# A change to a kernel

A Trainium2 kernel in raw Bass. Each change is traced through the code before it is run; then its result is given, and at the end why.

## The inputs

From the reference program:

~~~python
kernel_name = 'mk_decoder_postln_d2_seqx_r8_f597c8'
~~~

The reference program's inputs, by name, type and shape:

~~~text
x: float32 [32, 128, 128]
ctx_1024: float32 [32, 128, 128]
L0_attn_Wq: float32 [128, 2048]
L0_attn_Wk: float32 [128, 2048]
L0_attn_Wv: float32 [128, 2048]
L0_attn_Wo: float32 [2048, 128]
L0_attn_omega: float32 [16, 32]
L0_attn_mu_raw: float32 [16]
L0_attn_sigma_raw: float32 [16]
L0_attn_eta_raw: float32 [16]
L0_attn_gamma_raw: float32 [16]
L0_attn_tau: float32 [16]
L0_attn_nu_raw: float32 [16]
L0_xattn_igate_w: float32 [8, 384]
L0_xattn_igate_b: float32 [8]
L0_xattn_fgate_w: float32 [8, 384]
L0_xattn_fgate_b: float32 [8]
L0_xattn_ln_scale: float32 [128]
L0_ffn_gate_w: float32 [128, 8]
L0_ffn_gate_b: float32 [8]
L0_ffn_sh_w1: float32 [128, 512]
L0_ffn_sh_b1: float32 [512]
L0_ffn_sh_w2: float32 [512, 128]
L0_ffn_sh_b2: float32 [128]
L0_ffn_ew1: float32 [8, 128, 512]
L0_ffn_eb1: float32 [8, 512]
L0_ffn_ew2: float32 [8, 512, 128]
L0_ffn_eb2: float32 [8, 128]
L1_attn_Wqt: float32 [128, 32]
L1_attn_Wkt: float32 [128, 32]
L1_attn_Wqs: float32 [128, 96]
L1_attn_Wks: float32 [128, 96]
L1_attn_Wv: float32 [128, 128]
L1_attn_Wout: float32 [128, 128]
L1_attn_bout: float32 [128]
L1_attn_w_sigma: float32 [1]
L1_xattn_W: float32 [128, 256]
L1_xattn_b: float32 [128]
L1_ffn_gate_w: float32 [8, 128]
L1_ffn_lb_bias: float32 [8]
L1_ffn_expert_gate_w: float32 [8, 64, 128]
L1_ffn_expert_up_w: float32 [8, 64, 128]
L1_ffn_expert_down_w: float32 [8, 128, 64]
L1_ffn_shared_gate_w: float32 [128, 128]
L1_ffn_shared_up_w: float32 [128, 128]
L1_ffn_shared_down_w: float32 [128, 128]
~~~

## The kernel

This version passes the check below. Parts that the changes do not touch are left out, as marked.

~~~python
import math
from contextlib import ExitStack
import concourse.bass as bass
from concourse import mybir
B, N, D = 32, 128, 128
GB = 4
G = B // GB
W = GB * N
H0, DH0 = 16, 64
H1, DH1 = 8, 16
E0, I0 = 8, 512
CH = I0 // 128
E0S = E0 + 1
H2, DH2 = 16, 8
H2T = H2 // 4
E1, I1 = 8, 64
PAIRS = E1 * I1 // 128
BLK = PAIRS + 1
NEG = -1.0e30
LNS = 6
def decoder(nc, a, out, x5_scratch, x5T_scratch):
    fp32 = mybir.dt.float32
    ALU = mybir.AluOpType
    ACT = mybir.ActivationFunctionType
    X = mybir.AxisListType.X
    with ExitStack() as ctx:
        def sb(name, *shape):
            return ctx.enter_context(nc.sbuf_tensor(name, list(shape), fp32))
        def sem(name):
            return ctx.enter_context(nc.semaphore(name))
        bank = [ctx.enter_context(nc.psum_tensor(f"bank{i}", [128, W], fp32)) for i in range(8)]
        def rows(ap, d=D):
            return ap[:, 0:GB * d].rearrange("p (b d) -> p b d", b=GB)
        work = sb("work", 128, 24 * W)
        wk = [work[:, i * W:(i + 1) * W] for i in range(24)]
        streamed = ("x_row", "x_T", "ctx_row", "ctx_T")
        phase2 = ("w_g1", "w_u1", "w_d1", "sel2")
        res = {name: sb("sb_" + name, *a[name].shape) for name in a
               if name not in streamed + phase2 + ("dist", "tramp", "wvT0", "wo0")}
        res["dist"], res["tramp"] = wk[0][:, 0:N], wk[0][:, N:2 * N]
        res["wvT0"], res["wo0"] = (work[:, i * W:(i + 4) * W].rearrange("p (h d) -> p h d", h=H0) for i in (4, 8))
        late, at = {}, 10 * W
        for name in phase2:
            shape = a[name].shape
            size = shape[1] * shape[2]
            late[name] = work[0:shape[0], at:at + size].rearrange("p (k n) -> p k n", k=shape[1])
            at += size
        ident, dist, mask_ij, mask_ji, tramp, cols = (res[k] for k in
# ... lines 49 to 53 left out
        cosT, sinT, dec, dec_inv, wgt, bias_t = (sb(n, 128, H0, N) for n in
                                                 ("cosT", "sinT", "dec", "dec_inv", "wgt", "bias_t"))
        vo = sb("vo", 128, H0, D)
        par = res["par"]
        p_abs = sb("p_abs", 128, 4 * H0)
        p_sp = sb("p_sp", 128, 4 * H0)
        p_sig = sb("p_sig", 128, H0 + 1)
        p_col = sb("p_col", 128, 6, H0)
        q_scale = sb("q_scale", 128, 1)
        x_row, x_T, ctx_T = sb("x_row", 128, GB, D), sb("x_T", 128, W), sb("ctx_T", 128, W)
        v1 = sb("v1", 128, GB, H1, DH1 + 1)
        act_row = [sb(f"act_row{i}", 128, GB, D) for i in range(2)]
        act_T = sb("act_T", 128, W)
        resid = rows(wk[21])
# ... lines 68 to 73 left out
        gate = [wk[6 + i][0:8, :] for i in range(6)] + [sb("gate_ones", 8, W)]
# ... lines 75 to 81 left out
        csum, cbc = sb("csum", 128, GB), rows(wk[11])
        sel = sb("sel", 128, GB, E1)
        logit1, sel1 = sb("logit1", 128, G, GB, E1), sb("sel1", 128, G, GB, E1)
        router_sum = sb("router_sum", 128, 2, E1)
        wmean = sb("wmean", 8, 4)
        selT = wk[7][0:8, :]
        loaded, tables, par_a, par_v = sem("loaded"), sem("tables"), sem("par_a"), sem("par_v")
        in_x, in_ctx = sem("in_x"), sem("in_ctx")
        chain_v, chain_a = sem("chain_v"), sem("chain_a")
        q_proj, k_proj, v_proj = sem("q_proj"), sem("k_proj"), sem("v_proj")
        q_parts, k_parts, qk_rot = sem("q_parts"), sem("k_parts"), sem("qk_rot")
        squares, norms, norms_sb, diag_done = sem("squares"), sem("norms"), sem("norms_sb"), sem("diag_done")
        v_sb, score, maha, log_done = sem("v_sb"), sem("score"), sem("maha"), sem("log_done")
# ... lines 95 to 101 left out
        gate_max, gate_tot = sem("gate_max"), sem("gate_tot")
        mx_bc, arg_done, dmat, ctx_masked, qk1, c_done, num = (sem(n) for n in (
            "mx_bc", "arg_done", "dmat", "ctx_masked", "qk1", "c_done", "num"))
# ... lines 105 to 107 left out
        qkv2, q2_sb, kv2_sb, k2_masked, s2, z2, p2, pT2, pT2_sb, o2 = (sem(n) for n in (
            "qkv2", "q2_sb", "kv2_sb", "k2_masked", "s2", "z2", "p2", "pT2", "pT2_sb", "o2"))
# ... lines 110 to 112 left out
        tot, sums_done, in2, selT_ps, selT_sb = (sem(n) for n in ("tot", "sums_done", "in2", "selT_ps", "selT_sb"))
        gup, silu, h_done, y4, f_stats, f_rstd, f_out, out_done = (sem(n) for n in (
            "gup", "silu", "h_done", "y4", "f_stats", "f_rstd", "f_out", "out_done"))
        block = ctx.enter_context(nc.Block())
        @block.sync
        def _(sp):
            for name in res:
                sp.dma_start(res[name][:], a[name]).then_inc(loaded, 16)
            sp.sem_inc(stored, 16)
            sp.sem_inc(out_done, 16)
            with sp.Fori(0, G) as g:
                def src(name):
                    v = a[name]
                    return v[bass.ds(g, 1)].rearrange("g p n -> (g p) n")
                sp.wait_ge(stored, g * 32 + 16)
                sp.wait_ge(ln_out, g * LNS + 1)
                sp.dma_start(ctx_T[:], src("ctx_T")).then_inc(in_ctx, 16)
                sp.dma_start(wk[23][:], src("ctx_row")).then_inc(in_ctx, 16)
                sp.wait_ge(act_T_sb, g * 5 + 5)
                sp.dma_start(x5_scratch[bass.ds(g, 1)].rearrange("g p n -> (g p) n"),
                             act_row[0][:].rearrange("p b d -> p (b d)")).then_inc(stored, 16)
                sp.dma_start(x5T_scratch[bass.ds(g, 1)].rearrange("g p n -> (g p) n"),
                             act_T[:]).then_inc(stored, 16)
            sp.wait_ge(stored, G * 32 + 16)
            sp.wait_ge(f_out, 1)
            for name in phase2:
                sp.dma_start(late[name], a[name]).then_inc(in2, 16)
            with sp.Fori(0, G) as g:
                sp.wait_ge(f_out, g + 1)
                sp.wait_ge(out_done, g * 16 + 16)
                sp.dma_start(x_row[:].rearrange("p b d -> p (b d)"),
                             x5_scratch[bass.ds(g, 1)].rearrange("g p n -> (g p) n")).then_inc(in2, 16)
                sp.dma_start(x_T[:], x5T_scratch[bass.ds(g, 1)].rearrange("g p n -> (g p) n")).then_inc(in2, 16)
                sp.wait_ge(f_out, g + 2)
                sp.dma_start(out[bass.ds(g, 1)].rearrange("g b t d -> t (g b) d"),
                             act_row[0][:]).then_inc(out_done, 16)
            sp.wait_ge(out_done, 16 * G + 16)
        @block.vector
        def _(dve):
            v = nc.vector
            count = [0]
            def link(ins):
                count[0] += 1
                ins.then_inc(chain_v, 1)
                dve.wait_ge(chain_v, count[0])
            def restart():
                dve.sem_clear(chain_v)
                count[0] = 0
            restart()
            dve.wait_ge(loaded, 16 * len(res))
            v.scalar_tensor_tensor(p_abs[:], par[:, 0:64], -1.0, par[:, 0:64], ALU.mult, ALU.min).then_inc(par_v, 1)
            dve.wait_ge(par_a, 1)
            link(v.scalar_tensor_tensor(p_sp[:], par[:, 0:64], 0.0, p_abs[:], ALU.max, ALU.add))
            dve.wait_ge(par_a, 2)
            link(v.tensor_scalar(p_sig[:], p_sig[:], 1.0, None, ALU.add))
            link(v.reciprocal(p_sig[:], p_sig[:]))
            sig, eta, gam, nu = (p_sp[:, 16 * i:16 * i + 16] for i in range(4))
            tau = par[:, 64:80]
            mu = p_sig[:, 0:H0]
            neg_mu, coef, amp, neg_amp, base, rmu = (p_col[:, i, :] for i in range(6))
            link(v.tensor_scalar(mu, mu, 1.0e-4, None, ALU.add))
            v.tensor_scalar(neg_mu, mu, -1.0, None, ALU.mult)
            link(v.reciprocal(rmu, mu))
            link(v.scalar_tensor_tensor(amp, sig, 0.5, rmu, ALU.mult, ALU.mult))
            v.tensor_scalar(neg_amp, amp, -1.0, None, ALU.mult)
            link(v.tensor_tensor(base, eta, gam, ALU.add))
# ... lines 179 to 186 left out
            C3 = 2 * math.pi - C1 - C2
            PI = 3.1415925
            ang, turns, red = dec, dec_inv, wgt
            for h in range(H0):
                last = v.tensor_scalar(ang[:, h], tramp[:], res["freq"][:, h:h + 1], None, ALU.mult)
            link(last)
            for shift, dst in ((0.0, sinT), (0.25, cosT)):
                link(v.tensor_scalar(turns[:], ang[:], 1 / (2 * math.pi), shift, ALU.mult, ALU.add))
                link(v.tensor_scalar(turns[:], turns[:], MAGIC, None, ALU.add))
                link(v.tensor_scalar(turns[:], turns[:], -MAGIC, None, ALU.add))
                if shift:
                    dve.wait_ge(par_a, 3)
                link(v.scalar_tensor_tensor(red[:], turns[:], -C1, ang[:], ALU.mult, ALU.add))
                link(v.scalar_tensor_tensor(red[:], turns[:], -C2, red[:], ALU.mult, ALU.add))
                link(v.scalar_tensor_tensor(red[:], turns[:], -C3, red[:], ALU.mult, ALU.add))
                if shift:
                    link(v.tensor_scalar(red[:], red[:], math.pi / 2, None, ALU.add))
                v.tensor_scalar(red[:], red[:], PI, -PI, ALU.min, ALU.max).then_inc(par_v, 1)
            dve.wait_ge(par_a, 4)
            link(v.tensor_scalar(sinT[:], sinT[:], sgn, None, ALU.mult))
            for h in range(H0):
                last = v.tensor_scalar(dec[:, h], dist[:], neg_mu[:, h:h + 1], -30.0, ALU.mult, ALU.max)
            last.then_inc(par_v, 1)
            dve.wait_ge(par_a, 5)
            v.reciprocal(dec_inv[:], dec[:])
            link(v.tensor_tensor(bias_t[:], dec[:], dec[:], ALU.mult))
            for h in range(H0):
                last = v.tensor_scalar(bias_t[:, h], bias_t[:, h], neg_amp[:, h:h + 1], base[:, h:h + 1],
                                       ALU.mult, ALU.add)
            link(last)
            for h in range(H0):
                last = v.tensor_scalar(wgt[:, h], bias_t[:, h], nu[:, h:h + 1], None, ALU.mult)
            link(last)
            link(v.reciprocal(wgt[:], wgt[:]))
            link(v.scalar_tensor_tensor(wgt[:], dec[:], -2.0, wgt[:], ALU.mult, ALU.mult))
            v.memset(v1[:], 1.0).then_inc(par_v, 1)
            dve.wait_ge(par_a, 6)
            mask_b = mask_ij[:].unsqueeze(1).broadcast_to([128, H0, N])
            v.tensor_tensor(res["gate_w"][:, 1], res["gate_w"][:, 1], res["gate_w"][:, 2], ALU.add)
            v.memset(v2[:], 1.0)
            v.memset(gate[6][:], 1.0).then_inc(ln_out, 1)
            v.scalar_tensor_tensor(bias_t[:], bias_t[:], -0.5 * DH0, mask_b, ALU.mult, ALU.add).then_inc(tables, 1)
            dve.wait_ge(tables, 1)
            def norm(g, i, src, dst, stats=ln_stats, rs=ln_rstd, per=LNS, done=None):
                for b in range(GB):
                    last = v.bn_stats(st[:, b, :], src[:, b])
                link(last)
                for b in range(GB):
                    last = v.bn_aggr(mv[:, b, :], st[:, b, :])
                last.then_inc(stats, 1)
                dve.wait_ge(rs, g * per + i + 1)
                for b in range(GB):
                    last = v.tensor_scalar(dst[:, b], src[:, b], mv[:, b, 0:1], rstd[:, b:b + 1],
                                           ALU.subtract, ALU.mult)
                last.then_inc(done, 1)
            def bc(m):
                return m.unsqueeze(2).broadcast_to([128, m.shape[1], 8])
            def top2(p, oh1, oh2, m1, m2, t, r):
                rk = rank.unsqueeze(1).broadcast_to([128, m1.shape[1], 8])
                for oh, m in ((oh1, m1), (oh2, m2)):
                    q = p if oh is oh1 else t
                    link(v.tensor_reduce(m, q, X, ALU.max))
                    link(v.tensor_tensor(oh, q, bc(m), ALU.is_equal))
                    link(v.tensor_tensor(oh, oh, rk, ALU.mult))
                    link(v.tensor_reduce(r, oh, X, ALU.max))
                    link(v.tensor_tensor(oh, rk, bc(r), ALU.is_equal))
                    if oh is oh1:
                        link(v.scalar_tensor_tensor(t, oh, -4.0, p, ALU.mult, ALU.add))
            with dve.Fori(0, G) as g:
# ... lines 256 to 258 left out
                for s in range(H0 + 5):
# ... lines 260 to 277 left out
                    if 0 <= h < H0:
                        M = rows(wk[(11, 21)[h % 2]])
# ... lines 280 to 284 left out
                        link(last)
                        v.scalar_tensor_tensor(M, M, 0.0, bc_h(wgt, h), ALU.min, ALU.mult).then_inc(maha, 1)
                    h = s - 3
                    if 0 <= h < H0:
# ... lines 289 to 303 left out
                link(v.tensor_scalar(logf[:], bank[0][32:40, :], b_f, None, ALU.add))
                v.scalar_tensor_tensor(nabs[:], logf[:], -1.0, logf[:], ALU.mult, ALU.min).then_inc(gate_v, 1)
                dve.wait_ge(gate_a, g + 1)
                link(v.scalar_tensor_tensor(logf[:], logf[:], 0.0, e_g[:], ALU.min, ALU.subtract))
# ... lines 308 to 311 left out
                v.scalar_tensor_tensor(a_g[:], bank[0][0:8, :], b_i, csum_f[:], ALU.add,
                                       ALU.subtract).then_inc(gate_rows, 1)
                dve.wait_ge(gate_rows, g + 1)
                for b in range(GB):
                    c = slice(b * N, b * N + N)
                    last = v.tensor_tensor_scan(m_g[:, c], one[:, c], a_g[:, c], -3.0e38, ALU.mult, ALU.max)
                last.then_inc(gate_max, 1)
                dve.wait_ge(gate_max, g + 1)
                v.tensor_tensor(csum_f[:], csum_f[:], m_g[:], ALU.add).then_inc(gate_tot, 1)
                dve.wait_ge(gate_aT, g + 1)
                link(v.tensor_copy(aT[:].rearrange("p b h -> p (b h)"), bank[2][:, 0:GB * H1]))
                for s in range(H1 + 1):
                    if s < H1:
                        dve.wait_ge(mx_bc, g * H1 + s + 1)
                        if s >= 2:
                            dve.wait_ge(c_done, g * H1 + s - 1)
# ... lines 328 to 370 left out
                link(v.tensor_reduce(m1, pr, X, ALU.max))
                v.tensor_tensor(t, pr, bc(m1), ALU.subtract).then_inc(rt_v, 1)
                dve.wait_ge(rt_a, g + 1)
                link(v.tensor_reduce(ssum, ex, X, ALU.add))
# ... lines 375 to 399 left out
                        for b in range(GB):
                            last = v.scalar_tensor_tensor(acc[:, b], y[:, b], wexp[:, b, e - 1:e], acc[:, b],
                                                          ALU.mult, ALU.add)
                        last.then_inc(moe_acc, 1)
                    dve.wait_ge(moe_acc, g * E0S + e + 1)
                norm(g, 3, resid, act_row[0], done=ln_out)
                dve.wait_ge(qkv2, g + 1)
                v.tensor_scalar(wk[0][:], bank[0][:], q_scale[:], None, ALU.mult).then_inc(q2_sb, 1)
                for s in range(H2):
                    dve.wait_ge(s2, g * H2 + s + 1)
                    S = rows(bank[4 + s % 2])
                    link(v.tensor_reduce(negmax[:, s % 2, :], S, X, ALU.max, negate=True))
                    if s >= 3:
                        dve.wait_ge(pT2, g * H2 + s - 2)
                    v.tensor_tensor(rows(wk[4 + s % 3]), S, negmax[:, s % 2, :].unsqueeze(2)
                                    .broadcast_to([128, GB, N]), ALU.add).then_inc(z2, 1)
                dve.wait_ge(o2, g * H2 + H2)
                ov = [bank[6 + i][:, 0:2 * H2 * (DH2 + 1)].rearrange("p (b h d) -> p b h d", b=2, h=H2)
# ... lines 418 to 483 left out
        def _(act):
            count = [0]
            def link(ins):
                count[0] += 1
                ins.then_inc(chain_a, 1)
                act.wait_ge(chain_a, count[0])
            def restart():
                act.sem_clear(chain_a)
                count[0] = 0
            def fn(o, i, f, **k):
                return nc.scalar.activation(o, i, f, **k)
            restart()
            act.preload_act_table_set("natural_log_exp_and_others")
            act.wait_ge(par_v, 1)
            link(fn(p_abs[:], p_abs[:], ACT.Exp))
            fn(p_abs[:], p_abs[:], ACT.Ln, bias=1.0).then_inc(par_a, 1)
            fn(p_sig[:], par[:, 80:97], ACT.Exp, scale=-1.0).then_inc(par_a, 1)
            for i, dst in enumerate((sinT, cosT)):
                act.wait_ge(par_v, 2 + i)
                fn(dst[:], wgt[:], ACT.Sin).then_inc(par_a, 1)
            act.preload_act_table_set("natural_log_exp_and_others")
            for c in range(4):
                act.wait_ge(fold, c + 1)
                fn(vo[:, 4 * c:4 * c + 4].rearrange("p h d -> p (h d)"), bank[c][:], ACT.Copy).then_inc(fold_sb, 1)
            act.wait_ge(par_v, 4)
            fn(dec[:], dec[:], ACT.Exp).then_inc(par_a, 1)
            act.wait_ge(par_v, 5)
            fn(bias_t[:], bias_t[:], ACT.Ln).then_inc(par_a, 1)
            def norm(g, i, stats=ln_stats, rs=ln_rstd, per=LNS):
                act.wait_ge(stats, g * per + i + 1)
                link(fn(ln_t[:], mv[:, :, 1], ACT.Ln, bias=res["cols"][:, 5:6]))
                fn(rstd[:], ln_t[:], ACT.Exp, scale=-0.5).then_inc(rs, 1)
            def to_T(g, i, src_bank):
                act.wait_ge(act_tr, g * 5 + i + 1)
                fn(act_T[:], src_bank[:], ACT.Copy).then_inc(act_T_sb, 1)
            with act.Fori(0, G) as g:
                restart()
                for s in range(H0 + 7):
                    h = s - 4
                    if 0 <= h < H0:
# ... lines 524 to 526 left out
                        P = rows(wk[13 + h % 3])
# ... lines 528 to 553 left out
                    if 0 <= h < H0:
                        act.wait_ge(maha, g * H0 + h + 1)
                        fn(wk[(11, 21)[h % 2]][:], wk[(11, 21)[h % 2]][:], ACT.Ln, bias=1.0).then_inc(log_done, 1)
                norm(g, 0)
                to_T(g, 0, bank[4])
                act.wait_ge(gate_v, g + 1)
                link(fn(gate[1][:], gate[0][:], ACT.Exp))
                fn(gate[1][:], gate[1][:], ACT.Ln, bias=res["cols"][0:8, 6:7]).then_inc(gate_a, 1)
                for h in range(H1):
                    act.wait_ge(arg_done, g * H1 + h + 1)
                    fn(wk[h % 2][:], wk[h % 2][:], ACT.Exp).then_inc(dmat, 1)
                act.wait_ge(gate_T, g + 1)
                fn(eM[:].rearrange("p b h -> p (b h)"), bank[0][:, 0:GB * H1], ACT.Exp, scale=-1.0).then_inc(gate_eM, 1)
                norm(g, 1)
                norm(g, 2)
                to_T(g, 1, bank[6])
                act.wait_ge(rt_v, g + 1)
                fn(rt[4][:], rt[3][:], ACT.Exp).then_inc(rt_a, 1)
                for e in range(E0S):
                    for c in range(CH):
                        act.wait_ge(up, g * E0S * CH + e * CH + c + 1)
                        if e >= 2:
                            act.wait_ge(down, g * E0S + e - 1)
                        fn(wk[4 * (e % 2) + c][:], bank[c][:], ACT.Gelu_apprx_tanh,
                           bias=res["b_up"][:, e, c:c + 1]).then_inc(gelu, 1)
                act.preload_act_table_set("natural_log_exp_and_others")
                norm(g, 3)
                to_T(g, 2, bank[6])
                act.wait_ge(qkv2, g + 1)
                fn(wk[1][:], bank[1][:], ACT.Copy).then_inc(kv2_sb, 1)
                fn(v2[:, :, :, 0:DH2], bank[2][:].rearrange("p (b h d) -> p b h d", b=GB, h=H2),
                   ACT.Copy).then_inc(kv2_sb, 1)
                for s in range(H2 + 2):
                    if s < H2:
                        act.wait_ge(z2, g * H2 + s + 1)
                        fn(wk[4 + s % 3][:], wk[4 + s % 3][:], ACT.Exp).then_inc(p2, 1)
                    h = s - 2
                    if h >= 0:
# ... lines 592 to 601 left out
            act.wait_ge(rl_v, G)
            fn(work[:, 0:B * E1], logit1[:].rearrange("p g b e -> p (g b e)"), ACT.Exp, scale=-1.0).then_inc(rl_a, 1)
            act.wait_ge(sums_done, 1)
            with act.Fori(0, G) as g:
# ... lines 606 to 611 left out
                    fn(wk[p % 2][:], bank[p % 2][:], ACT.Silu).then_inc(silu, 1)
                act.preload_act_table_set("natural_log_exp_and_others")
                norm(g, 0, f_stats, f_rstd, 1)
        @block.gpsimd
        def _(pool):
            q = nc.gpsimd
            pool.wait_ge(loaded, 16 * len(res))
            with pool.Fori(0, G) as g:
                for name, tile in (("x_T", x_T[:]), ("x_row", x_row[:].rearrange("p b d -> p (b d)"))):
                    q.dma_start(tile, a[name][bass.ds(g, 1)].rearrange("g p n -> (g p) n")).then_inc(in_x, 16)
                for s in range(H0 + 5):
                    if s < H0:
                        pool.wait_ge(q_parts, g * H0 + s + 1)
                        if s >= 2:
                            pool.wait_ge(score, g * H0 + s - 1)
                        q.tensor_tensor(wk[4 + s % 2][:], wk[0][:], wk[1][:], ALU.add).then_inc(qk_rot, 1)
                    h = s - 1
                    if 0 <= h < H0:
                        pool.wait_ge(norms_sb, g * H0 + h + 1)
                        if h >= 2:
                            pool.wait_ge(score, g * H0 + h - 1)
                        q.tensor_tensor(rows(wk[(22, 10)[h % 2]]), ident[:].unsqueeze(1).broadcast_to([128, GB, N]),
                                        nrm[:, h % 2, 0:4].unsqueeze(2).broadcast_to([128, GB, N]),
                                        ALU.mult).then_inc(diag_done, 1)
                    if s < H0:
                        pool.wait_ge(k_parts, g * H0 + s + 1)
                        q.tensor_tensor(wk[6 + s % 2][:], wk[2][:], wk[3][:], ALU.add).then_inc(qk_rot, 1)
                    h = s - 5
                    if 0 <= h < H0:
                        pool.wait_ge(sums_inv, g * H0 + h + 1)
                        P = rows(wk[13 + h % 3])
                        q.tensor_tensor(P, P, rsum[:, h % 2, :].unsqueeze(2).broadcast_to([128, GB, N]),
                                        ALU.mult).then_inc(prob, 1)
                pool.wait_ge(in_ctx, g * 32 + 32)
                for h in range(H1):
                    if h >= 2:
                        pool.wait_ge(qk1, g * H1 + h - 1)
                    q.tensor_tensor(wk[2 + h % 2][:], ctx_T[:], head_mask1[:, h:h + 1].broadcast_to([128, W]),
                                    ALU.mult).then_inc(ctx_masked, 1)
                pool.wait_ge(ln_out, g * LNS + 4)
                q.tensor_tensor(rows(wk[10]), act_row[1][:],
                                res["b_sh"][:].unsqueeze(1).broadcast_to([128, GB, D]), ALU.add).then_inc(xb_done, 1)
                pool.wait_ge(xb_done, g * 2 + 1)
                q.tensor_tensor(rows(wk[10]), rows(wk[10]), act_row[1][:], ALU.add).then_inc(xb_done, 1)
                for h in range(H2):
                    pool.wait_ge(kv2_sb, g * 2 + 1)
                    if h >= 2:
                        pool.wait_ge(s2, g * H2 + h - 1)
                    q.tensor_tensor(wk[2 + h % 2][:], wk[1][:], head_mask2[:, h:h + 1].broadcast_to([128, W]),
                                    ALU.mult).then_inc(k2_masked, 1)
        @block.tensor
        def _(pe):
            def mm(o, l, r, start=True, stop=True):
                return nc.tensor.matmul(o, l, r, start=start, stop=stop, skip_group_check=True)
            def transposes(dst, src, sem_out):
                for b in range(GB):
                    last = nc.tensor.transpose(rows(dst)[:, b], src[:, b], ident[:])
                last.then_inc(sem_out, 1)
            pe.wait_ge(loaded, 16 * len(res))
            for c in range(4):
                for h in range(4 * c, 4 * c + 4):
                    last = mm(rows(bank[c])[:, h % 4], res["wvT0"][:, h], res["wo0"][:, h], start=h % 4 == 0)
                last.then_inc(fold, 1)
            pe.wait_ge(fold_sb, 4)
            pe.wait_ge(tables, 1)
            with pe.Fori(0, G) as g:
                pe.wait_ge(in_x, g * 32 + 32)
                for s in range(H0 + 7):
# ... lines 680 to 687 left out
                    if 0 <= h < H0:
# ... lines 689 to 691 left out
                        S = bank[4 + h % 2]
# ... lines 693 to 732 left out
                pe.wait_ge(act_T_sb, g * 5 + 1)
                mm(bank[0][0:40, :], gw[:, 0], act_T[:], start=False).then_inc(gates, 1)
                def gate_columns(dst, src, sem_out):
                    for b in range(GB):
                        last = mm(dst[:, b * H1:b * H1 + H1], src[:, b * N:b * N + N], ident[0:8, 0:8], start=b == 0)
                    last.then_inc(sem_out, 1)
# ... lines 739 to 742 left out
                for s in range(H1 + 2):
                    if s < H1:
                        if s >= 2:
                            pe.wait_ge(arg_done, g * H1 + s - 1)
                        else:
                            pe.wait_ge(gate_max, g + 1)
                        mm(bank[4 + s % 2][:], res["sel8"][:, s], gate[5][:]).then_inc(mx_bc, 1)
                        pe.wait_ge(ctx_masked, g * H1 + s + 1)
                        if s >= 2:
                            pe.wait_ge(c_done, g * H1 + s - 1)
                        for b in range(GB):
                            last = mm(rows(bank[6 + s % 2])[:, b], rows(wk[2 + s % 2])[:, b], rows(act_T)[:, b],
                                      start=b == 0)
# ... lines 756 to 772 left out
                for s in range(E0S + 1):
                    if s < E0S:
                        for c in range(CH):
                            if s > 0:
                                pe.wait_ge(gelu, g * E0S * CH + (s - 1) * CH + c + 1)
                            mm(bank[c][:], res["w_up"][:, s, c * 128:c * 128 + 128], act_T[:]).then_inc(up, 1)
                    e = s - 1
                    if e >= 0:
# ... lines 781 to 796 left out
                            last = mm(rows(bank[7])[:, b], wexpT[:, b * N:b * N + N], res["b_down"][:],
                                      start=b == 0)
                        last.then_inc(rt_bias, 1)
                pe.wait_ge(ln_out, g * LNS + 5)
                transposes(bank[6], act_row[0], act_tr)
                pe.wait_ge(act_T_sb, g * 5 + 3)
                mm(bank[0][:], res["wq2"][:], act_T[:])
                mm(bank[1][:], res["wk2"][:], act_T[:])
                for b in range(GB):
                    last = mm(rows(bank[2])[:, b], rows(act_T)[:, b], res["wv2"][:], start=b == 0)
                last.then_inc(qkv2, 1)
                pe.wait_ge(q2_sb, g + 1)
                pe.wait_ge(kv2_sb, g * 2 + 2)
                ov = [bank[6 + i][:, 0:2 * H2 * (DH2 + 1)].rearrange("p (b h d) -> p b h d", b=2, h=H2)
                      for i in range(2)]
                for s in range(H2 + 3):
                    if s < H2:
                        pe.wait_ge(k2_masked, g * H2 + s + 1)
                        if s >= 2:
# ... lines 816 to 819 left out
                        last.then_inc(s2, 1)
                    h = s - 2
                    if 0 <= h < H2:
                        pe.wait_ge(p2, g * H2 + h + 1)
                        if h >= 2:
                            pe.wait_ge(pT2_sb, g * H2 + h - 1)
                        transposes(bank[2 + h % 2], rows(wk[4 + h % 3]), pT2)
                    h = s - 3
                    if h >= 0:
                        pe.wait_ge(pT2_sb, g * H2 + h + 1)
                        for b in range(GB):
                            last = mm(ov[b // 2][:, b % 2, h, :], rows(wk[7 + h % 2])[:, b], v2[:, b, h, :],
                                      start=h == 0 and b % 2 == 0)
# ... lines 833 to 857 left out
            with pe.Fori(0, G) as g:
# ... lines 859 to 861 left out
                last.then_inc(selT_ps, 1)
                pe.wait_ge(in2, g * 32 + 32 + 16 * len(phase2))
                for s in range(BLK + 1):
                    p = s
# ... lines 866 to 883 left out
def layouts(inp):
# ... lines 885 to 887 left out
    def row_groups(x):
        return c(x.reshape(G, GB, N, D).transpose(0, 2, 1, 3).reshape(G, N, W))
    def T_groups(x):
        return c(x.reshape(G, GB, N, D).transpose(0, 3, 1, 2).reshape(G, D, W))
    def tile(v):
        return c(np.tile(v.reshape(1, -1), (128, 1)))
    def heads(w, parts):
        r = w.reshape(D, 2, H0, DH0)
        return c(np.stack([r[:, p] for p in parts], 2).reshape(D, H0, len(parts) * DH0))
    def spread(i_gate, f_gate, shape):
        r = np.zeros((40,) + shape[1:], i_gate.dtype)
        r[0:8], r[32:40] = i_gate.reshape(shape), f_gate.reshape(shape)
        return r
    i = np.arange(128)
    f32 = np.float32
    cols = np.zeros((128, 40), f32)
# ... lines 904 to 910 left out
    a = dict(
# ... lines 912 to 914 left out
        dist=np.abs(i[:, None] - i).astype(f32),
        mask_ij=np.where(i[:, None] >= i, 0, NEG).astype(f32),
        mask_ji=np.where(i[:, None] <= i, 0, NEG).astype(f32),
        tramp=c(np.tile(i.astype(f32), (128, 1))),
        cols=cols,
        par=tile(np.concatenate([f["L0_attn_" + k] for k in
                                 ("sigma_raw", "eta_raw", "gamma_raw", "nu_raw", "tau", "mu_raw")]
                                + [f["L1_attn_w_sigma"]])),
        freq=c(np.tile(f["L0_attn_omega"].T, (4, 1))),
        wq0=heads(f["L0_attn_Wq"], (0, 1)), wk0=heads(f["L0_attn_Wk"], (0, 1)),
        wvT0=c(f["L0_attn_Wv"].T.reshape(2, H0, DH0, D).transpose(0, 2, 1, 3).reshape(128, H0, D)),
        wo0=c(f["L0_attn_Wo"].reshape(2, H0, DH0, D).transpose(0, 2, 1, 3).reshape(128, H0, D)),
        gate_w=spread(f["L0_xattn_igate_w"], f["L0_xattn_fgate_w"], (H1, 3, D)).transpose(2, 1, 0).copy(),
        gate_b=spread(f["L0_xattn_igate_b"], f["L0_xattn_fgate_b"], (H1, 1)),
        ln_scale=tile(f["L0_xattn_ln_scale"]),
        sel8=c(np.broadcast_to(-1.0 * (e[:, None] == e)[:, :, None], (8, 8, 128)).astype(f32)),
        gw0=c(f["L0_ffn_gate_w"]), gate_b0=tile(f["L0_ffn_gate_b"]),
        w_up=c(np.concatenate([f["L0_ffn_sh_w1"][None], f["L0_ffn_ew1"]]).transpose(1, 0, 2)),
        b_up=c(np.concatenate([f["L0_ffn_sh_b1"][None], f["L0_ffn_eb1"]]).reshape(E0S, CH, 128).transpose(2, 0, 1)),
        w_down=c(np.concatenate([f["L0_ffn_sh_w2"][None], f["L0_ffn_ew2"]])
                 .reshape(E0S, CH, 128, D).transpose(2, 0, 1, 3)),
        b_sh=tile(f["L0_ffn_sh_b2"]), b_down=c(f["L0_ffn_eb2"]),
        wq2=c(np.concatenate([f["L1_attn_Wqt"], f["L1_attn_Wqs"]], 1)),
        wk2=c(np.concatenate([f["L1_attn_Wkt"], f["L1_attn_Wks"]], 1)),
# ... lines 939 to 951 left out
def kernel(**inputs):
# ... lines 953 to 957 left out
    aps = {k: nc.dram_tensor("in_" + k, v.shape, fp32, kind="ExternalInput").ap() for k, v in arrays.items()}
    out = nc.dram_tensor("out", (B, N, D), fp32, kind="ExternalOutput").ap()
    x5 = nc.dram_tensor("x5_scratch", (G, 128, W), fp32, kind="Internal").ap()
    x5T = nc.dram_tensor("x5T_scratch", (G, 128, W), fp32, kind="Internal").ap()
# ... lines 962 to 965 left out
~~~

## The check

Each version is built for the chip and then run in the instruction-level simulator with its race detector on. The run must end, and the outputs must be finite and agree with the reference within bounds. A version can fail by a data race, a semaphore race, a deadlock, NaN or inf, wrong values, a read of memory that it has not written, or a refusal by the build. The simulator fills memory that was never written with NaN and refuses most reads of bytes that still belong to an earlier tile.

## Change 1, to the kernel above

~~~diff
--- before.py
+++ after.py
@@ -19,13 +19,13 @@
 NEG = -1.0e30
 LNS = 6
 def decoder(nc, a, out, x5_scratch, x5T_scratch):
-    fp32 = mybir.dt.float32
+    fp32, bf16 = mybir.dt.float32, mybir.dt.bfloat16
     ALU = mybir.AluOpType
     ACT = mybir.ActivationFunctionType
     X = mybir.AxisListType.X
     with ExitStack() as ctx:
-        def sb(name, *shape):
-            return ctx.enter_context(nc.sbuf_tensor(name, list(shape), fp32))
+        def sb(name, *shape, dtype=fp32):
+            return ctx.enter_context(nc.sbuf_tensor(name, list(shape), dtype))
         def sem(name):
             return ctx.enter_context(nc.semaphore(name))
         bank = [ctx.enter_context(nc.psum_tensor(f"bank{i}", [128, W], fp32)) for i in range(8)]
@@ -36,9 +36,13 @@
         streamed = ("x_row", "x_T", "ctx_row", "ctx_T")
         phase2 = ("w_g1", "w_u1", "w_d1", "sel2")
         res = {name: sb("sb_" + name, *a[name].shape) for name in a
-               if name not in streamed + phase2 + ("dist", "tramp", "wvT0", "wo0")}
+               if name not in streamed + phase2 + ("dist", "tramp", "wvT0", "wo0", "sel24")}
         res["dist"], res["tramp"] = wk[0][:, 0:N], wk[0][:, N:2 * N]
+        res["sel24"] = work[0:72, 2 * W:4 * W].rearrange("p (h n) -> p h n", h=H1)
+        sel24, m_parts = sb("sel24", 72, H1, 128, dtype=bf16), sb("m_parts", 72, W, dtype=bf16)
         res["wvT0"], res["wo0"] = (work[:, i * W:(i + 4) * W].rearrange("p (h d) -> p h d", h=H0) for i in (4, 8))
+        for_tables = ("par", "cols", "tramp", "freq", "dist", "mask_ij")
+        rest = [name for name in res if name not in for_tables]
         late, at = {}, 10 * W
         for name in phase2:
             shape = a[name].shape
@@ -58,7 +62,7 @@
         p_abs = sb("p_abs", 128, 4 * H0)
         p_sp = sb("p_sp", 128, 4 * H0)
         p_sig = sb("p_sig", 128, H0 + 1)
-        p_col = sb("p_col", 128, 6, H0)
+        p_col = sb("p_col", 128, 7, H0)
         q_scale = sb("q_scale", 128, 1)
         x_row, x_T, ctx_T = sb("x_row", 128, GB, D), sb("x_T", 128, W), sb("ctx_T", 128, W)
         v1 = sb("v1", 128, GB, H1, DH1 + 1)
@@ -85,7 +89,8 @@
         router_sum = sb("router_sum", 128, 2, E1)
         wmean = sb("wmean", 8, 4)
         selT = wk[7][0:8, :]
-        loaded, tables, par_a, par_v = sem("loaded"), sem("tables"), sem("par_a"), sem("par_v")
+        loaded, loaded_first, tables, par_a, par_v = (sem(n) for n in (
+            "loaded", "loaded_first", "tables", "par_a", "par_v"))
         in_x, in_ctx = sem("in_x"), sem("in_ctx")
         chain_v, chain_a = sem("chain_v"), sem("chain_a")
         q_proj, k_proj, v_proj = sem("q_proj"), sem("k_proj"), sem("v_proj")
@@ -116,7 +121,9 @@
         block = ctx.enter_context(nc.Block())
         @block.sync
         def _(sp):
-            for name in res:
+            for name in for_tables:
+                sp.dma_start(res[name][:], a[name]).then_inc(loaded_first, 16)
+            for name in rest:
                 sp.dma_start(res[name][:], a[name]).then_inc(loaded, 16)
             sp.sem_inc(stored, 16)
             sp.sem_inc(out_done, 16)
@@ -159,7 +166,7 @@
                 dve.sem_clear(chain_v)
                 count[0] = 0
             restart()
-            dve.wait_ge(loaded, 16 * len(res))
+            dve.wait_ge(loaded_first, 16 * len(for_tables))
             v.scalar_tensor_tensor(p_abs[:], par[:, 0:64], -1.0, par[:, 0:64], ALU.mult, ALU.min).then_inc(par_v, 1)
             dve.wait_ge(par_a, 1)
             link(v.scalar_tensor_tensor(p_sp[:], par[:, 0:64], 0.0, p_abs[:], ALU.max, ALU.add))
@@ -169,7 +176,7 @@
             sig, eta, gam, nu = (p_sp[:, 16 * i:16 * i + 16] for i in range(4))
             tau = par[:, 64:80]
             mu = p_sig[:, 0:H0]
-            neg_mu, coef, amp, neg_amp, base, rmu = (p_col[:, i, :] for i in range(6))
+            neg_mu, coef, amp, neg_amp, base, rmu, rnu = (p_col[:, i, :] for i in range(7))
             link(v.tensor_scalar(mu, mu, 1.0e-4, None, ALU.add))
             v.tensor_scalar(neg_mu, mu, -1.0, None, ALU.mult)
             link(v.reciprocal(rmu, mu))
@@ -190,38 +197,38 @@
             for h in range(H0):
                 last = v.tensor_scalar(ang[:, h], tramp[:], res["freq"][:, h:h + 1], None, ALU.mult)
             link(last)
-            for shift, dst in ((0.0, sinT), (0.25, cosT)):
-                link(v.tensor_scalar(turns[:], ang[:], 1 / (2 * math.pi), shift, ALU.mult, ALU.add))
-                link(v.tensor_scalar(turns[:], turns[:], MAGIC, None, ALU.add))
-                link(v.tensor_scalar(turns[:], turns[:], -MAGIC, None, ALU.add))
-                if shift:
-                    dve.wait_ge(par_a, 3)
-                link(v.scalar_tensor_tensor(red[:], turns[:], -C1, ang[:], ALU.mult, ALU.add))
-                link(v.scalar_tensor_tensor(red[:], turns[:], -C2, red[:], ALU.mult, ALU.add))
-                link(v.scalar_tensor_tensor(red[:], turns[:], -C3, red[:], ALU.mult, ALU.add))
-                if shift:
-                    link(v.tensor_scalar(red[:], red[:], math.pi / 2, None, ALU.add))
-                v.tensor_scalar(red[:], red[:], PI, -PI, ALU.min, ALU.max).then_inc(par_v, 1)
+            link(v.tensor_scalar(turns[:], ang[:], 1 / (2 * math.pi), MAGIC, ALU.mult, ALU.add))
+            link(v.tensor_scalar(turns[:], turns[:], -MAGIC, None, ALU.add))
+            link(v.scalar_tensor_tensor(red[:], turns[:], -C1, ang[:], ALU.mult, ALU.add))
+            link(v.scalar_tensor_tensor(red[:], turns[:], -C2, red[:], ALU.mult, ALU.add))
+            link(v.scalar_tensor_tensor(red[:], turns[:], -C3, red[:], ALU.mult, ALU.add))
+            link(v.tensor_scalar(red[:], red[:], PI, -PI, ALU.min, ALU.max))
+            v.tensor_scalar(turns[:], red[:], math.pi / 2, -2 * math.pi, ALU.is_gt, ALU.mult).then_inc(par_v, 1)
+            dve.wait_ge(par_v, 2)
+            link(v.scalar_tensor_tensor(turns[:], red[:], math.pi / 2, turns[:], ALU.add, ALU.add))
+            v.tensor_scalar(turns[:], turns[:], PI, -PI, ALU.min, ALU.max).then_inc(par_v, 1)
             dve.wait_ge(par_a, 4)
             link(v.tensor_scalar(sinT[:], sinT[:], sgn, None, ALU.mult))
             for h in range(H0):
                 last = v.tensor_scalar(dec[:, h], dist[:], neg_mu[:, h:h + 1], -30.0, ALU.mult, ALU.max)
             last.then_inc(par_v, 1)
             dve.wait_ge(par_a, 5)
-            v.reciprocal(dec_inv[:], dec[:])
             link(v.tensor_tensor(bias_t[:], dec[:], dec[:], ALU.mult))
             for h in range(H0):
                 last = v.tensor_scalar(bias_t[:, h], bias_t[:, h], neg_amp[:, h:h + 1], base[:, h:h + 1],
                                        ALU.mult, ALU.add)
+            last.then_inc(par_v, 1)
+            link(v.reciprocal(rnu, nu))
+            link(v.tensor_scalar(rnu, rnu, -2.0, None, ALU.mult))
+            v.memset(v1[:], 1.0)
+            v.memset(m_parts[:], 0.0)
+            dve.wait_ge(par_a, 6)
+            for h in range(H0):
+                last = v.scalar_tensor_tensor(wgt[:, h], dec[:, h], rnu[:, h:h + 1], wgt[:, h], ALU.mult, ALU.mult)
             link(last)
-            for h in range(H0):
-                last = v.tensor_scalar(wgt[:, h], bias_t[:, h], nu[:, h:h + 1], None, ALU.mult)
-            link(last)
-            link(v.reciprocal(wgt[:], wgt[:]))
-            link(v.scalar_tensor_tensor(wgt[:], dec[:], -2.0, wgt[:], ALU.mult, ALU.mult))
-            v.memset(v1[:], 1.0).then_inc(par_v, 1)
-            dve.wait_ge(par_a, 6)
             mask_b = mask_ij[:].unsqueeze(1).broadcast_to([128, H0, N])
+            dve.wait_ge(loaded, 16 * len(rest))
+            v.tensor_copy(sel24[:], res["sel24"])
             v.tensor_tensor(res["gate_w"][:, 1], res["gate_w"][:, 1], res["gate_w"][:, 2], ALU.add)
             v.memset(v2[:], 1.0)
             v.memset(gate[6][:], 1.0).then_inc(ln_out, 1)
@@ -315,8 +322,11 @@
                 for b in range(GB):
                     c = slice(b * N, b * N + N)
                     last = v.tensor_tensor_scan(m_g[:, c], one[:, c], a_g[:, c], -3.0e38, ALU.mult, ALU.max)
-                last.then_inc(gate_max, 1)
-                dve.wait_ge(gate_max, g + 1)
+                link(last)
+                link(v.tensor_copy(m_parts[0:8, :], m_g[:]))
+                link(v.tensor_tensor(logf[:], m_g[:], m_parts[0:8, :], ALU.subtract))
+                link(v.tensor_copy(m_parts[32:40, :], logf[:]))
+                v.tensor_tensor(m_parts[64:72, :], logf[:], m_parts[32:40, :], ALU.subtract).then_inc(gate_max, 1)
                 v.tensor_tensor(csum_f[:], csum_f[:], m_g[:], ALU.add).then_inc(gate_tot, 1)
                 dve.wait_ge(gate_aT, g + 1)
                 link(v.tensor_copy(aT[:].rearrange("p b h -> p (b h)"), bank[2][:, 0:GB * H1]))
@@ -403,7 +413,7 @@
                         last.then_inc(moe_acc, 1)
                     dve.wait_ge(moe_acc, g * E0S + e + 1)
                 norm(g, 3, resid, act_row[0], done=ln_out)
-                dve.wait_ge(qkv2, g + 1)
+                dve.wait_ge(qkv2, g * 3 + 2)
                 v.tensor_scalar(wk[0][:], bank[0][:], q_scale[:], None, ALU.mult).then_inc(q2_sb, 1)
                 for s in range(H2):
                     dve.wait_ge(s2, g * H2 + s + 1)
@@ -498,17 +508,21 @@
             link(fn(p_abs[:], p_abs[:], ACT.Exp))
             fn(p_abs[:], p_abs[:], ACT.Ln, bias=1.0).then_inc(par_a, 1)
             fn(p_sig[:], par[:, 80:97], ACT.Exp, scale=-1.0).then_inc(par_a, 1)
-            for i, dst in enumerate((sinT, cosT)):
-                act.wait_ge(par_v, 2 + i)
-                fn(dst[:], wgt[:], ACT.Sin).then_inc(par_a, 1)
+            act.wait_ge(par_v, 2)
+            fn(sinT[:], wgt[:], ACT.Sin).then_inc(par_a, 1)
+            act.wait_ge(par_v, 3)
+            fn(cosT[:], dec_inv[:], ACT.Sin).then_inc(par_a, 1)
             act.preload_act_table_set("natural_log_exp_and_others")
+            act.wait_ge(par_a, 4)
+            act.wait_ge(par_v, 4)
+            link(fn(dec_inv[:], dec[:], ACT.Exp, scale=-1.0))
+            fn(dec[:], dec[:], ACT.Exp).then_inc(par_a, 1)
+            act.wait_ge(par_v, 5)
+            link(fn(bias_t[:], bias_t[:], ACT.Ln))
+            fn(wgt[:], bias_t[:], ACT.Exp, scale=-1.0).then_inc(par_a, 1)
             for c in range(4):
                 act.wait_ge(fold, c + 1)
                 fn(vo[:, 4 * c:4 * c + 4].rearrange("p h d -> p (h d)"), bank[c][:], ACT.Copy).then_inc(fold_sb, 1)
-            act.wait_ge(par_v, 4)
-            fn(dec[:], dec[:], ACT.Exp).then_inc(par_a, 1)
-            act.wait_ge(par_v, 5)
-            fn(bias_t[:], bias_t[:], ACT.Ln).then_inc(par_a, 1)
             def norm(g, i, stats=ln_stats, rs=ln_rstd, per=LNS):
                 act.wait_ge(stats, g * per + i + 1)
                 link(fn(ln_t[:], mv[:, :, 1], ACT.Ln, bias=res["cols"][:, 5:6]))
@@ -579,8 +593,9 @@
                 act.preload_act_table_set("natural_log_exp_and_others")
                 norm(g, 3)
                 to_T(g, 2, bank[6])
-                act.wait_ge(qkv2, g + 1)
+                act.wait_ge(qkv2, g * 3 + 1)
                 fn(wk[1][:], bank[1][:], ACT.Copy).then_inc(kv2_sb, 1)
+                act.wait_ge(qkv2, g * 3 + 3)
                 fn(v2[:, :, :, 0:DH2], bank[2][:].rearrange("p (b h d) -> p b h d", b=GB, h=H2),
                    ACT.Copy).then_inc(kv2_sb, 1)
                 for s in range(H2 + 2):
@@ -615,7 +630,8 @@
         @block.gpsimd
         def _(pool):
             q = nc.gpsimd
-            pool.wait_ge(loaded, 16 * len(res))
+            pool.wait_ge(loaded_first, 16 * len(for_tables))
+            pool.wait_ge(loaded, 16 * len(rest))
             with pool.Fori(0, G) as g:
                 for name, tile in (("x_T", x_T[:]), ("x_row", x_row[:].rearrange("p b d -> p (b d)"))):
                     q.dma_start(tile, a[name][bass.ds(g, 1)].rearrange("g p n -> (g p) n")).then_inc(in_x, 16)
@@ -667,7 +683,8 @@
                 for b in range(GB):
                     last = nc.tensor.transpose(rows(dst)[:, b], src[:, b], ident[:])
                 last.then_inc(sem_out, 1)
-            pe.wait_ge(loaded, 16 * len(res))
+            pe.wait_ge(loaded_first, 16 * len(for_tables))
+            pe.wait_ge(loaded, 16 * len(rest))
             for c in range(4):
                 for h in range(4 * c, 4 * c + 4):
                     last = mm(rows(bank[c])[:, h % 4], res["wvT0"][:, h], res["wo0"][:, h], start=h % 4 == 0)
@@ -746,7 +763,7 @@
                             pe.wait_ge(arg_done, g * H1 + s - 1)
                         else:
                             pe.wait_ge(gate_max, g + 1)
-                        mm(bank[4 + s % 2][:], res["sel8"][:, s], gate[5][:]).then_inc(mx_bc, 1)
+                        mm(bank[4 + s % 2][:], sel24[:, s], m_parts[:]).then_inc(mx_bc, 1)
                         pe.wait_ge(ctx_masked, g * H1 + s + 1)
                         if s >= 2:
                             pe.wait_ge(c_done, g * H1 + s - 1)
@@ -800,13 +817,12 @@
                 pe.wait_ge(ln_out, g * LNS + 5)
                 transposes(bank[6], act_row[0], act_tr)
                 pe.wait_ge(act_T_sb, g * 5 + 3)
-                mm(bank[0][:], res["wq2"][:], act_T[:])
-                mm(bank[1][:], res["wk2"][:], act_T[:])
+                mm(bank[1][:], res["wk2"][:], act_T[:]).then_inc(qkv2, 1)
+                mm(bank[0][:], res["wq2"][:], act_T[:]).then_inc(qkv2, 1)
                 for b in range(GB):
                     last = mm(rows(bank[2])[:, b], rows(act_T)[:, b], res["wv2"][:], start=b == 0)
                 last.then_inc(qkv2, 1)
                 pe.wait_ge(q2_sb, g + 1)
-                pe.wait_ge(kv2_sb, g * 2 + 2)
                 ov = [bank[6 + i][:, 0:2 * H2 * (DH2 + 1)].rearrange("p (b h d) -> p b h d", b=2, h=H2)
                       for i in range(2)]
                 for s in range(H2 + 3):
@@ -823,6 +839,8 @@
                         pe.wait_ge(p2, g * H2 + h + 1)
                         if h >= 2:
                             pe.wait_ge(pT2_sb, g * H2 + h - 1)
+                        else:
+                            pe.wait_ge(kv2_sb, g * 2 + 2)
                         transposes(bank[2 + h % 2], rows(wk[4 + h % 3]), pT2)
                     h = s - 3
                     if h >= 0:
@@ -927,7 +945,7 @@
         gate_w=spread(f["L0_xattn_igate_w"], f["L0_xattn_fgate_w"], (H1, 3, D)).transpose(2, 1, 0).copy(),
         gate_b=spread(f["L0_xattn_igate_b"], f["L0_xattn_fgate_b"], (H1, 1)),
         ln_scale=tile(f["L0_xattn_ln_scale"]),
-        sel8=c(np.broadcast_to(-1.0 * (e[:, None] == e)[:, :, None], (8, 8, 128)).astype(f32)),
+        sel24=c(np.broadcast_to(-1.0 * (np.arange(72)[:, None] % 32 == e)[:, :, None], (72, 8, 128)).astype(f32)),
         gw0=c(f["L0_ffn_gate_w"]), gate_b0=tile(f["L0_ffn_gate_b"]),
         w_up=c(np.concatenate([f["L0_ffn_sh_w1"][None], f["L0_ffn_ew1"]]).transpose(1, 0, 2)),
         b_up=c(np.concatenate([f["L0_ffn_sh_b1"][None], f["L0_ffn_eb1"]]).reshape(E0S, CH, 128).transpose(2, 0, 1)),
~~~

### Trace

1. Hunks in order.
- `bf16` and an optional `dtype` on `sb`.
- `res["sel24"]` staged in wk[2..3] on 72 partitions; bf16 tiles `sel24` and `m_parts`; input names split into `for_tables` and `rest`.
- `p_col` grows to 7 columns, adding `rnu`.
- New semaphore `loaded_first`; SP loads in two groups.
- DVE first wait becomes `loaded_first`.
- Sine and cosine arguments rebuilt in `wgt` and `dec_inv`; `dec_inv` and `wgt` partly moved to ACT.
- `m_parts` filled in three pieces at partitions 0, 32 and 64; `gate_max` moved to the last piece.
- `qkv2` rises by 3 per group; waits in DVE and ACT changed.
- ACT prologue reordered, with `fold_sb` last.
- Pool and PE wait on both load semaphores.
- PE broadcasts with `sel24` and `m_parts` into bank 4/5.
- `kv2_sb` wait moved to the transposes.
- Input `sel8` replaced by `sel24`, shape (72, 8, 128).

2. Staging shape. 8 × 128 = 1024 fp32 columns, and `2 * W:4 * W` is 1024 columns, so the view fits. Space: the old `sb_sel8` took 4096 bytes per partition; the new tiles take 2048 + 1024, plus 64 for `p_col`. The total shrinks.

3. Who writes `sel24` before PE reads it? The DMA is counted in `loaded`; `dve.wait_ge(loaded, 16 * len(rest))` precedes `v.tensor_copy(sel24[:], res["sel24"])`. The later `tables` increment is on the same strict-FIFO engine, and DVE itself and PE wait on `tables`. Reuse of wk[2..3] in the group loop comes after that. `sel24` has 0 at rows 8..31 and 40..63 and -1 where row % 32 equals e, and all products are exact. Nothing is wrong here in the printed lines.

4. Load split. In the printed lines, before the full `loaded` wait DVE reads `par`, `tramp`, `freq`, `dist`, and `sgn`, whose definition is left out. The printed names are all in `for_tables`. Both waits ask for the full total of their semaphore, so partial DMA completions cannot satisfy them. SP order is harmless.

5. `par_v` counts. Value 1 comes from `p_abs`, 2 from the `is_gt` op, 3 from the clamp of `turns`, 4 from `dec`, 5 from `bias_t`. ACT waits for 1, 2, 3, 4, 5 in that order. `par_a` counts: Ln 1, `p_sig` 2, sine 3, cosine 4, `dec` 5, `wgt` 6. DVE waits for 1, 2, 4, 5, 6. No cycle: ACT needs `par_v` 5, which needs `par_a` 5, already issued by ACT before that wait. PE's fold needs only loads, and `fold_sb` follows later.

6. Can `wgt` be overwritten while Sin reads it? The removed `par_a` 3 wait guarded a second write of `red`; that write no longer exists. The cosine argument lives in `dec_inv`. ACT rewrites `dec_inv` only after `act.wait_ge(par_a, 4)`, and rewrites `wgt` only after `par_v` 5, with its own Sin already waited on. DVE's reads of `wgt` precede the link on `turns`. Closed.

7. Arithmetic. Cosine: `red` in [-PI, PI], plus pi/2, minus 2pi where `red` > pi/2, stays in range. `wgt`: ACT gives exp(-ln(bias)), and DVE multiplies by `dec` and `rnu` = -2/nu, equal to the old -2·dec/(bias·nu). `dec_inv` = exp(-x) with x ≥ -30 stays finite. The final rewrite of `bias_t` follows `par_a` 6, so it is after ACT's second read.

8. The three pieces. `m_g` is the scan output in a `gate` row, and the old matmul read it as `gate[5]`, that is wk[11][0:8], start partition 0. First piece: `link(v.tensor_copy(m_parts[0:8, :], m_g[:]))`, start 0. Remainder: `v.tensor_tensor(logf[:], m_g[:], m_parts[0:8, :], ALU.subtract)`, inputs at 0 and 0. That instruction is legal, and each step is linked.

9. Second piece: `v.tensor_copy(m_parts[32:40, :], logf[:])` has one input; an output in another quadrant is not an input mismatch. It is linked as well.

10. Third piece: `v.tensor_tensor(m_parts[64:72, :], logf[:], m_parts[32:40, :], ALU.subtract)`. Where does `logf` start? Its definition is left out, but the kept line `v.scalar_tensor_tensor(logf[:], logf[:], 0.0, e_g[:], ALU.min, ALU.subtract)` pairs it with `e_g`. ACT's result counted by `gate_a` is `gate[1]`, a view `wk[7][0:8, :]` at partition 0. The `gate` list has only [0:8] rows and `gate_ones`, also 8 rows. An 8-partition `logf` in this list starts at 0. The other tensor input starts at partition 32.

11. Is that pair allowed? Both inputs are in SBUF and neither is a pointer scalar. The Trainium skill's VectorE page says the compiler back end compares start partitions of the SBUF inputs of `tensor_tensor` and refuses with NCC_IBIR297 when they differ. Here 0 ≠ 32. No schedule or wait changes this, since it is a property of the instruction, and it is emitted once in the loop body. Even if `logf` were elsewhere, it could satisfy this line only by starting at 32, which would then break its pairing with `m_parts[0:8, :]`-side neighbour `e_g` at 0.

12. Remaining places: PE's matmul has both operands bf16, K = 72, N = 512, one bank. The zero memset covers the gap rows. For reuse in the next group, DVE has waited on `mx_bc` up to g·8+8.

13. `qkv2`: after group g values are 3g+1 (bank 1), 3g+2 (bank 0), 3g+3 (bank 2). ACT reads bank 1 at 3g+1 while PE writes banks 0 and 2; DVE reads bank 0 at 3g+2. The first score needs `k2_masked`, hence `kv2_sb` 2g+1. Transposes into bank 2 at h = 0 wait for `kv2_sb` 2g+2, so ACT's read of bank 2 is over, and `v2` is complete before its use at s = 3. Sound.

14. Weighing: the synchronisation and the numbers hold wherever they are printed. The single fault is the subtract with inputs at partitions 0 and 32, met at build time before any execution. The forecast is a refusal by the build.

Verdict before the run: the build refuses it (chance of passing: 5 in 100).

### Result

The version passed the check.

## Why change 1 passed

A near version read memory that it had not written, or went out of bounds:

~~~text
RuntimeError: Attempt to read data for sbuf tensor work (id: 6) accessed memory that's uninitialized
~~~

From that version to this one:

~~~diff
--- before.py
+++ after.py
@@ -40,8 +40,8 @@
         res["dist"], res["tramp"] = wk[0][:, 0:N], wk[0][:, N:2 * N]
         res["sel24"] = work[0:72, 2 * W:4 * W].rearrange("p (h n) -> p h n", h=H1)
+        sel24, m_parts = sb("sel24", 72, H1, 128, dtype=bf16), sb("m_parts", 72, W, dtype=bf16)
+        res["wvT0"], res["wo0"] = (work[:, i * W:(i + 4) * W].rearrange("p (h d) -> p h d", h=H0) for i in (4, 8))
         for_tables = ("par", "cols", "tramp", "freq", "dist", "mask_ij")
         rest = [name for name in res if name not in for_tables]
-        sel24, m_parts = sb("sel24", 72, H1, 128, dtype=bf16), sb("m_parts", 72, W, dtype=bf16)
-        res["wvT0"], res["wo0"] = (work[:, i * W:(i + 4) * W].rearrange("p (h d) -> p h d", h=H0) for i in (4, 8))
         late, at = {}, 10 * W
         for name in phase2:
~~~

The fragile place is the split of the input names. SP now loads only `for_tables` and then `for name in rest:`, and `rest` is a list fixed when `rest = [name for name in res if name not in for_tables]` runs.

`res["wvT0"]` and `res["wo0"]` are not in the first comprehension. They are added later as views of `work`, in wk[4..7] and wk[8..11]. Here their assignment stands before the `rest` line, so both names are in `rest`, SP loads them, and `16 * len(rest)` counts them.

The near version builds `rest` first. Neither name is then in either list. The waits still come out even, because SP and the waiters use the same short list, so PE passes `pe.wait_ge(loaded, 16 * len(rest))` and its fold reads `res["wvT0"][:, h], res["wo0"][:, h]`, which no DMA wrote. That fits the message about uninitialized bytes of `work`. The message names no instruction; the fold is the likely reader. `sel24` is also staged in `work`, but it joins `res` before `rest` in both versions.

The deciding rule comes from the code: a Python list does not see keys added to `res` afterwards. The near version's error is the message's evidence.

The trace in hindsight. Step 11 went wrong. It took `v.tensor_tensor(m_parts[64:72, :], logf[:], m_parts[32:40, :], ALU.subtract)` as a certain build refusal. The Trainium skill's VectorE page does state NCC_IBIR297 for differing start partitions, but the start of `logf` was inferred, and that this check's build applies the rule was assumed. If `logf` starts at 0, the build in this check did not apply that rule to the line.

The page's trn2 hang model, which the trace never applied, predicts no hang with `logf` at 0: the following `csum_f` add, if its output is a `gate` row (the definition is left out), starts at quadrant 0 after an output at quadrant 2, so it is held. This is not run on a chip.

Step 4 counted full totals but never asked whether `rest` holds every remaining input. Comparing the place of `rest = [...]` with the assignments to `res["wvT0"]` and `res["wo0"]` would have shown the real risk and its closure.

To carry over. When one load loop is split into name lists taken from a dictionary, check that every key is added before the list is built. Waits that use the list's own length cannot reveal a missing load.
